# A change to a kernel

A Trainium2 kernel in raw Bass. Each change is traced through the code before it is run; then its result is given, and at the end why.

## The inputs

From the reference program:

~~~python
kernel_name = 'mk_early_fusion_d2_tok_img1024_r4_6b12f5'
~~~

The reference program's inputs, by name, type and shape:

~~~text
x: float32 [64, 3, 96, 96]
txt: float32 [64, 77, 256]
L0_tok_W: float32 [768, 256]
L0_tok_b: float32 [256]
L0_attn_W1: float32 [256, 512]
L0_attn_b1: float32 [512]
L0_attn_W2: float32 [256, 512]
L0_attn_b2: float32 [512]
L0_attn_conv_w: float32 [512, 4]
L0_attn_conv_b: float32 [512]
L0_attn_A_log: float32 [512, 16]
L0_attn_x_proj_w: float32 [512, 96]
L0_attn_dt_proj_w: float32 [64, 512]
L0_attn_dt_proj_b: float32 [512]
L0_attn_D_skip: float32 [512]
L0_attn_Wo: float32 [512, 256]
L0_attn_bo: float32 [256]
L0_ffn_Wq: float32 [256, 1024]
L0_ffn_bq: float32 [1024]
L0_ffn_Wk: float32 [256, 1024]
L0_ffn_bk: float32 [1024]
L0_ffn_Wv: float32 [256, 1024]
L0_ffn_bv: float32 [1024]
L0_ffn_Wr: float32 [256, 16]
L0_ffn_br: float32 [16]
L0_ffn_Wo: float32 [256, 256]
L0_ffn_bo: float32 [256]
L1_attn_Wq: float32 [256, 1024]
L1_attn_Wk: float32 [256, 256]
L1_attn_Wv: float32 [256, 256]
L1_attn_Wo: float32 [1024, 256]
L1_ffn_w_router: float32 [256, 8]
L1_ffn_wi: float32 [8, 256, 1024]
L1_ffn_wo: float32 [8, 1024, 256]
~~~

## The kernel

This version passes the check below. Parts that the changes do not touch are left out, as marked.

~~~python
from contextlib import ExitStack
import concourse.bass as bass
from concourse import mybir
ALU = mybir.AluOpType
ACT = mybir.ActivationFunctionType
AX_X = mybir.AxisListType.X
F32 = mybir.dt.float32
BF16 = mybir.dt.bfloat16
I32 = mybir.dt.int32
U32 = mybir.dt.uint32
P = 128
SAMPLES = 64
# ... lines 13 to 15 left out
T = IMG + TXT
D = 256
KD = D // P
QUAD = 4
NQ = SAMPLES // QUAD
C = QUAD * T
KTOK = 768 // P
INNER = 512
J = INNER // P
# ... lines 25 to 34 left out
    def sb(self, name, shape, dt=F32):
        return self.ctx.enter_context(self.nc.sbuf_tensor(self.prefix + name, shape, dt))
    def ps(self, name, shape, dt=F32):
        return self.ctx.enter_context(self.nc.psum_tensor(self.prefix + name, shape, dt))
    def sem(self, name):
        self.semaphores.append(self.ctx.enter_context(self.nc.semaphore(self.prefix + name)))
        return self.semaphores[-1]
def layer_norm_stats(e, tile, stats, mv, veps, sem, base, spare):
    for s in range(QUAD):
        ins = e.bn_stats(stats[0:T, s, :], tile[0:T, s, :])
    ins.then_inc(sem, 1)
    e.wait_ge(sem, base + 1)
    e.memset(spare, 0.0)
    for s in range(QUAD):
        ins = e.bn_aggr(mv[0:T, s, :], stats[0:T, s, :])
    ins.then_inc(sem, 1)
    e.wait_ge(sem, base + 2)
    e.tensor_scalar(veps[0:T, :], mv[0:T, :, 1], EPS, None, ALU.add).then_inc(sem, 1)
def mixer_phase(nc, io, idf, h_out):
    with ExitStack() as ctx:
        m = Memory(nc, ctx, "m_")
        tokw = m.sb("tokw", [P, KTOK, D])
# ... lines 57 to 60 left out
        wo = m.sb("wo", [P, J, D])
        cols = m.sb("cols", [P, COLS])
        brow = m.sb("brow", [1, 2, D])
# ... lines 64 to 68 left out
        fresh = m.sb("fresh", [P, QUAD, D])
        h = m.sb("h", [P, QUAD, D])
# ... lines 71 to 75 left out
        stats = m.sb("stats", [P, QUAD, 6])
        mv = m.sb("mv", [P, QUAD, 2])
        spare = m.sb("spare", [1, 1])
        veps = m.sb("veps", [P, QUAD])
        rstd = m.sb("rstd", [P, QUAD])
        xn = m.sb("xn", [P, QUAD, D])
        xnt = m.sb("xnt", [P, KD, C])
# ... lines 83 to 92 left out
        py = m.ps("py", [P, J, 512])
# ... lines 94 to 96 left out
        weights = m.sem("weights")
# ... lines 98 to 102 left out
        consts = m.sem("consts")
# ... lines 104 to 111 left out
        d_xn = m.sem("d_xn")
# ... lines 113 to 136 left out
        def during(q):
            if not isinstance(q, int):
# ... lines 139 to 141 left out
            return q * (PRE + POST) + (3 + PRE - POST) - (3 if q == NQ - 1 else 0)
        def use(q, k):
            at = q - (2 if k in (TOK, XT, XT + 1) else 1)
            if isinstance(at, int) and at == -2:
                return (TOK, XT, XT + 1).index(k)
            if isinstance(at, int) and at < 1:
                return during(at) + k
            late = isinstance(at, int) and at == NQ - 2 and k > TOK
            return during(at) + (POST + k - (1 if late else 0))
        def out_use(q, r):
            if isinstance(q, int) and q == NQ - 1:
                return during(NQ - 1) + POST + r
# ... lines 154 to 156 left out
        def _(sp):
            sp.dma_start(tokw[:], io["tokw"].rearrange("(k p) n -> p k n", p=P)).then_inc(weights, 16)
            sp.dma_start(w1[:], io["w1"].rearrange("(k p) n -> p k n", p=P)).then_inc(weights, 16)
            sp.dma_start(w2[:], io["w2"].rearrange("(k p) n -> p k n", p=P)).then_inc(weights, 16)
            sp.dma_start(xpw[:], io["xpw"].rearrange("(k p) n -> p k n", p=P)).then_inc(weights, 16)
            sp.dma_start(dtw[:], io["dtw"]).then_inc(weights, 16)
            sp.dma_start(wo[:], io["wo0"].rearrange("(k p) n -> p k n", p=P)).then_inc(weights, 16)
            sp.dma_start(cols[:], io["cols"]).then_inc(weights, 16)
            sp.dma_start(brow[:], io["brow"][:, 0:2, :]).then_inc(weights, 16)
            def quad_of(tensor, q):
                return tensor[bass.ds(q * QUAD, QUAD), :, :].rearrange("s t d -> t s d")
            def load(q):
                if not first(q):
                    sp.wait_ge(proj, use(q - 1, TOK) + 1)
                sp.dma_start(patches[:], io["patches"][bass.ds(q, 1), :, :, :].rearrange("q p k n -> p (q k) n"))\
                    .then_inc(patch_in, 16)
                if not first(q):
                    sp.wait_ge(kept, 16 * q)
                    sp.wait_ge(d_xn, q)
                sp.dma_start(fresh[IMG:T, :, :], quad_of(io["txt"], q)).then_inc(text_in, 16)
            def keep(q):
# ... lines 178 to 187 left out
            load(0)
            for q in (0, 1):
                keep(q)
                load(q + 1)
            fetch(0)
            keep(2)
            load(3)
            with sp.Fori(1, NQ - 3) as q:
                store(q - 1)
                fetch(q)
                keep(q + 2)
                load(q + 3)
            for q in range(NQ - 3, NQ):
                store(q - 1)
                fetch(q)
                if q + 2 < NQ:
                    keep(q + 2)
            store(NQ - 1)
            sp.wait_ge(stored, 16 * NQ)
        @block.gpsimd
        def _(pool):
            pool.memset(ones[:], 1.0).then_inc(consts, 1)
            pool.memset(half[:], -0.5).then_inc(consts, 1)
            pool.memset(sel[:], 0.0).then_inc(consts, 1)
            for b in (0, 1):
                pool.memset(da[b][:, :, :, 0:1], 0.0).then_inc(consts, 1)
            pool.memset(upad[:, :, :, 0:TAPS - 1], 0.0).then_inc(consts, 1)
            pool.wait_ge(consts, 6)
            for a in range(3):
                part = sel[32 * a:32 * a + 32, :, :]
                pool.affine_select(out=part, in_=part, compare_op=ALU.not_equal, fill=1.0, base=0,
                                   pattern=[[-1, 2 * NS], [0, P]], channel_multiplier=1).then_inc(consts, 1)
            def pre_a(slot, q):
                if slot == 11:
                    pool.wait_ge(d_ln, q * 3 + 3)
                    pool.tensor_tensor(rstd[0:T, :], veps[0:T, :], half[0:T, :], ALU.pow).then_inc(g_rstd, 1)
# ... lines 224 to 236 left out
        def _(act):
            act.wait_ge(weights, 128)
# ... lines 239 to 242 left out
            act.wait_ge(consts, 9)
            act.preload_act_table_set("natural_log_exp_and_others")
            def pre_a(slot, q):
                if slot == 15:
                    act.wait_ge(proj, use(q, XT) + KD)
                    for k in range(KD):
                        act.activation(xnt[:, k, :], pp[(XT + k) % 2][:, 0:C], ACT.Copy).then_inc(a_xnt, 1)
# ... lines 250 to 292 left out
            def rows(n, q, b):
# ... lines 294 to 310 left out
            def step(n, q, b, more):
                ahead(rows, n, 2, q, b, more)
                ahead(decays, n, 1, q, b, more)
            def start():
                for n in range(2):
                    rows(n, 0, 0)
# ... lines 317 to 319 left out
        def _(dve):
            dve.wait_ge(weights, 128)
            dve.wait_ge(consts, 9)
            def pre_a(slot, q):
                if slot == 9:
# ... lines 325 to 331 left out
                    layer_norm_stats(dve, fresh, stats, mv, veps, d_ln, q * 3, spare[:])
                if slot == 12:
                    dve.wait_ge(g_rstd, q + 1)
                    for s in range(QUAD):
                        ins = dve.tensor_scalar(xn[0:T, s, :], fresh[0:T, s, :], mv[0:T, s, 0:1], rstd[0:T, s:s + 1],
                                                ALU.subtract, ALU.mult)
                    ins.then_inc(d_xn, 1)
# ... lines 339 to 412 left out
        def _(pe):
            pe.wait_ge(weights, 128)
            pe.wait_ge(consts, 9)
            def pre_a(slot, q):
                if slot == 7:
# ... lines 418 to 420 left out
                    for a in (0, 1):
                        out = pp[TOK % 2][:, a * D:(a + 1) * D]
                        for k in range(KTOK):
                            pe.matmul(out, patches[:, k, a * P:(a + 1) * P], tokw[:, k, :], start=(k == 0), stop=False)
                        ins = pe.matmul(out, ones[:, :], brow[:, 0, :], start=False, stop=True)
                    ins.then_inc(proj, 1)
                if slot == 13:
                    pe.wait_ge(d_xn, q + 1)
                    for k in range(KD):
# ... lines 430 to 433 left out
                        for s in range(QUAD):
                            ins = pe.transpose(pp[(XT + k) % 2][:, s * T:(s + 1) * T], xn[0:T, s, k * P:(k + 1) * P],
                                               idf[0:T, 0:T])
                        ins.then_inc(proj, 1)
            def pre_b(slot, q, b):
# ... lines 439 to 461 left out
                if slot in (10, 11):
                    for j in (2 * slot - 20, 2 * slot - 19):
                        if j == 0:
                            if not (isinstance(q, int) and q == NQ - 1):
# ... lines 466 to 473 left out
            def project(at, w, j):
                for k in range(KD):
                    ins = pe.matmul(pp[(at + j) % 2][:, 0:C], w[:, k, j * P:(j + 1) * P], xnt[:, k, :],
                                    start=(k == 0), stop=(k == KD - 1))
                ins.then_inc(proj, 1)
            def rows(n, q, b):
# ... lines 480 to 485 left out
            def step(n, q, b, more):
                ahead(rows, n, 3, q, b, more)
# ... lines 488 to 499 left out
            def output(q, b, r):
                if r == 0:
                    pe.wait_ge(d_yg, q * 2 + 2)
                    if isinstance(q, int) and q == NQ - 1:
                        pe.wait_ge(d_h, 2 * q)
                    elif isinstance(q, int) and q == NQ - 2:
                        pe.wait_ge(a_dt, NQ * J)
                    else:
                        pe.wait_ge(a_xnt, (q + 3) * KD)
                for a in (0, 1):
                    out = pp[r][0:T, a * D:(a + 1) * D]
                    for j in range(J):
                        pe.matmul(out, u[b][:, j, 2 * r + a, :], wo[:, j, :], start=(j == 0), stop=False)
                    ins = pe.matmul(out, ones[:, 0:T], brow[:, 1, :], start=False, stop=True)
                ins.then_inc(proj, 1)
            def start():
                for n in range(3):
                    rows(n, 0, 0)
# ... lines 518 to 520 left out
def first(q):
    return isinstance(q, int) and q == 0
def one(q):
    return isinstance(q, int) and q == 1
# ... lines 525 to 529 left out
def run_quads(eng, pre_b, pre_a, step, start):
    def slots(slot, q, b):
        if not isinstance(q, int) or -1 <= q < NQ - 1:
            pre_b(slot, q + 1, 1 - b)
        if not isinstance(q, int) or q < NQ - 2:
            pre_a(slot, q + 2)
    def quad(q, b):
        for n in range(NS):
            step(n, q, b, not (isinstance(q, int) and q == NQ - 1))
            slots(n, q, b)
    for q in (-2, -1):
        for slot in range(NS):
            slots(slot, q, q % 2)
    start()
    quad(0, 0)
    with eng.Fori(0, (NQ - 4) // 2) as i:
        quad(2 * i + 1, 1)
        quad(2 * i + 2, 0)
    for q in range(NQ - 3, NQ):
        quad(q, q % 2)
def make_identity(nc, idf):
    with ExitStack() as ctx:
        made = ctx.enter_context(nc.semaphore("identity_made"))
        block = ctx.enter_context(nc.Block())
        @block.gpsimd
        def _(pool):
            pool.memset(idf[:], 0.0).then_inc(made, 1)
            pool.wait_ge(made, 1)
            pool.affine_select(out=idf[:], in_=idf[:], compare_op=ALU.not_equal, fill=1.0, base=0,
                               pattern=[[-1, P]], channel_multiplier=1).then_inc(made, 1)
            pool.wait_ge(made, 2)
    return [made]
def in_steps(eng, stages, items, lead, unroll=4, base=0):
    tail = max(lag for lag, _ in stages)
    def step(i, t):
        for lag, work in stages:
            if not isinstance(i, int) or 0 <= i - lag < items:
                work(i + (base - lag), (t - lag) % unroll)
    for i in range(lead):
        step(i, i % unroll)
    with eng.Fori(0, (items - lead) // unroll) as m:
        for t in range(unroll):
            step(unroll * m + (lead + t), t)
    for i in range(items, items + tail):
        step(i, i % unroll)
def wait(eng, sem, value):
    if not isinstance(value, int) or value > 0:
# ... lines 577 to 583 stand in the diff
        self.veps = [m.sb(f"nveps{b}", [P, QUAD]) for b in (0, 1)]
        self.rstd = [m.sb(f"nrstd{b}", [P, QUAD]) for b in (0, 1)]
# ... lines 586 to 595 stand in the diff
        self.d_xn = m.sem("nd_xn")
        self.t_xt = m.sem("nt_xt")
        self.a_xt = m.sem("na_xt")
        self.t_lg = m.sem("nt_lg")
        self.d_lg = m.sem("nd_lg")
    def xt_out(self, q, t, k):
        return self.xnt[:, k, bass.ds(q * C, C)]
    def source(self, b):
# ... lines 604 to 613 stand in the diff
        pool.memset(self.ones[:], 1.0).then_inc(self.made, 1)
        pool.wait_ge(self.made, 2)
        def power(q, t):
            b = t % 2
            pool.wait_ge(self.d_st, q * 3 + 3)
            pool.tensor_tensor(self.rstd[b][0:T, :], self.veps[b][0:T, :], self.half[0:T, :], ALU.pow)\
                .then_inc(self.g_rstd, 1)
        in_steps(pool, [(0, power)], NQ, 4)
    def vector(self, dve):
# ... lines 623 to 647 stand in the diff
        def turn(q, t):
            b = t % 2
            pe.wait_ge(self.d_xn, q + 1)
            wait(pe, self.a_xt, (q - 1) * KD)
            for k in range(KD):
                for s in range(QUAD):
                    ins = pe.transpose(self.pt[b][:, k, s * T:(s + 1) * T], self.xn[b][0:T, s, k * P:(k + 1) * P],
                                       idf[0:T, 0:T])
            ins.then_inc(self.t_xt, 1)
            if self.sums is not None:
                wait(pe, self.d_lg, q - 1)
                for k in range(KD):
                    for s in range(QUAD):
                        ins = pe.matmul(self.sums[b][:, k, s:s + 1], self.xn[b][0:T, s, k * P:(k + 1) * P],
# ... lines 662 to 670 stand in the diff
                    .then_inc(self.a_xt, 1)
        in_steps(act, [(0, empty)], NQ, 4)
HEADS = 16
ACTIVE = 4
DH = 64
HEAD_W = 3 * DH
KB = KD + 1
def routed_phase(nc, io, idf, h_in, h_out):
    with ExitStack() as ctx:
        m = Memory(nc, ctx, "r_")
        xnt = m.sb("xnt", [P, KD, SAMPLES * T])
        wqkv = m.sb("wqkv", [P, KB, HEADS, HEAD_W])
        wr = m.sb("wr", [P, KD, HEADS])
        wo = m.sb("wo", [P, KD, D])
        br = m.sb("br", [SAMPLES, HEADS])
        brow = m.sb("brow", [1, D])
        xs = m.sb("xs", [P, KD, SAMPLES])
        ones = m.sb("ones", [P, P])
        picks = m.sb("picks", [P, SAMPLES, 2 * ACTIVE])
        heads = m.sb("heads", [P, SAMPLES, ACTIVE], I32)
        weights = m.sem("weights")
        consts = m.sem("consts")
        with ExitStack() as inner:
            n = Memory(nc, inner, "rn_")
            pt = [n.ps(f"pt{b}", [P, KD, 512]) for b in (0, 1)]
            sums = [n.ps(f"sums{b}", [P, KD, QUAD]) for b in (0, 1)]
            norm = Norm(n, xnt, pt, sums, lambda q: xs[:, :, bass.ds(q * QUAD, QUAD)])
# ... lines 698 to 711 stand in the diff
                pool.memset(wqkv[:, KD, :, :], 0.0).then_inc(consts, 1)
                pool.memset(ones[:], 1.0).then_inc(consts, 1)
# ... lines 714 to 719 stand in the diff
                norm.tensor(pe, idf)
            @block.vector
            def _(dve):
                norm.vector(dve)
        with ExitStack() as inner:
            n = Memory(nc, inner, "rr_")
            route(nc, n, inner, idf, xs, wr, br, ones, picks, heads, weights)
        with ExitStack() as inner:
            n = Memory(nc, inner, "ra_")
            routed_attention(nc, n, inner, idf, xnt, wqkv, wo, brow, ones, picks, heads, h_in, h_out)
def route(nc, m, ctx, idf, xs, wr, br, ones, picks, heads, weights):
    S = SAMPLES
    lg = m.sb("lg", [S, HEADS])
    top = m.sb("top", [S, 8])
    neg = m.sb("neg", [S, 2])
    ex = m.sb("ex", [S, HEADS])
    tot = m.sb("tot", [S, 4])
    dist = m.sb("dist", [S, HEADS])
    best = m.sb("best", [S, 8])
    index = m.sb("index", [S, 8], U32)
    ev = m.sb("ev", [S, ACTIVE + 1])
    pick = m.sb("pick", [S, 2 * ACTIVE])
    spread = m.sb("spread", [S, S, 2 * ACTIVE])
    pl = m.ps("pl", [P, 512])
    pp = m.ps("pp", [P, 512])
    t_l = m.sem("t_l")
    t_p = m.sem("t_p")
    d = m.sem("d")
    a = m.sem("a")
    block = ctx.enter_context(nc.Block())
    @block.tensor
    def _(pe):
        pe.wait_ge(weights, 6 * 16)
        for k in range(KD):
            ins = pe.matmul(pl[0:S, 0:HEADS], xs[:, k, :], wr[:, k, :], start=(k == 0), stop=(k == KD - 1))
        ins.then_inc(t_l, 1)
        pe.wait_ge(d, 13)
        pe.matmul(pp[:, :], ones[0:S, :], spread[:].rearrange("p s k -> p (s k)"), start=True, stop=True)\
            .then_inc(t_p, 1)
    @block.scalar
# ... lines 760 to 767 left out
    def _(dve):
# ... lines 769 to 774 left out
        dve.wait_ge(weights, 6 * 16)
        then(dve.scalar_tensor_tensor(out=lg[:], in0=pl[0:S, 0:HEADS], scalar=1.0 / T, in1=br[:],
# ... lines 777 to 796 left out
def routed_attention(nc, m, ctx, idf, xnt, wqkv, wo, brow, ones, picks, heads, h_in, h_out):
# ... lines 798 to 809 left out
    h = [m.sb(f"h{b}", [P, D]) for b in range(4)]
# ... lines 811 to 836 left out
    loaded = [m.sem(f"loaded{b}") for b in range(4)]
# ... lines 838 to 843 left out
    def _(sp):
        def load(s, t):
            if not isinstance(s, int):
# ... lines 847 to 849 left out
            sp.dma_start(h[t][0:T, :], h_in[bass.ds(s, 1), :, :].rearrange("s t d -> (s t) d")).then_inc(loaded[t], 16)
        def store(s, t):
            sp.wait_ge(d_h, s + 1)
            sp.dma_start(h_out[bass.ds(s, 1), :, :].rearrange("s t d -> (s t) d"), h[t][0:T, :]).then_inc(stored[t], 16)
        in_steps(sp, [(O, load), (OUT + 1, store)], N, LEAD)
# ... lines 855 to 857 left out
    def _(pool):
        for b in range(4):
            pool.memset(v[b][:, :, DH:], 1.0).then_inc(g_one, 1)
        def current(s, t):
            wait(pool, t_qkv, (s - 1) * 2)
            pool.tensor_copy(xcur[t % 2][:], xnt[:, :, bass.ds(s * T, T)]).then_inc(g_x, 1)
        in_steps(pool, [(SEL, current)], N, LEAD)
    @block.scalar
    def _(act):
        act.wait_ge(g_one, 4)
        def project(s, t):
# ... lines 869 to 873 left out
            act.activation(v[t][0:T, :, 0:DH], pv[0:T, 0:D].rearrange("p (a d) -> p a d", a=A), ACT.Copy)\
                .then_inc(a_v, 1)
        def weights(s, t):
# ... lines 877 to 888 left out
        in_steps(act, [(OT, out_turned), (TR, turned), (SC, weights), (QKV, project)], N, LEAD)
    @block.vector
    def _(dve):
        def select(s, t):
            wait(dve, t_qkv, (s - 1) * 2)
            for a in range(A):
                head = dve.value_load(heads[0:1, bass.ds(s, 1), a:a + 1].rearrange("p s a -> p (s a)"), min_val=0, max_val=HEADS - 1)
                ins = dve.tensor_scalar(wsel[t % 2][:, :, :, a, :],
                                        wqkv[:, :, bass.ds(head, 1), :].rearrange("p k h (x d) -> p k (h x) d", x=3),
                                        picks[:, bass.ds(s, 1), a:a + 1].rearrange("p s a -> p (s a)"), None, ALU.mult)
# ... lines 899 to 917 left out
        def residual(s, t):
            if isinstance(s, int):
                dve.wait_ge(loaded[t], 16 * (s // 4 + 1))
            else:
                dve.wait_ge(loaded[t], (s - t) * 4 + 16)
            dve.wait_ge(t_out, s + 1)
            dve.tensor_tensor(h[t][0:T, :], h[t][0:T, :], pout[0:T, 0:D], ALU.add).then_inc(d_h, 1)
        in_steps(dve, [(OUT, residual), (O, normal), (SC, shift), (SEL, select)], N, LEAD)
    @block.tensor
    def _(pe):
        pe.wait_ge(g_one, 4)
        def project(s, t):
# ... lines 930 to 943 left out
            pe.matmul(pv[0:T, 0:D], ones[0:1, 0:T], part[0:1, KD, :], start=True, stop=False)
            for k in range(KD):
                ins = pe.matmul(pv[0:T, 0:D], x[:, k, :], part[:, k, :], start=False, stop=(k == KD - 1))
            ins.then_inc(t_qkv, 1)
        def scores(s, t):
            pe.wait_ge(a_qk, s + 1)
            wait(pe, d_sh, s)
            for a in range(A):
                rows = slice(DH * (a % 2), DH * (a % 2) + DH)
                ins = pe.matmul(psc[0:T, a % 2, (a // 2) * T:(a // 2 + 1) * T], qk[t % 2][rows, a // 2, :], qk[t % 2][rows, 2 + a // 2, :],
# ... lines 954 to 976 left out
        def output(s, t):
            pe.wait_ge(a_ot, s + 1)
            wait(pe, d_h, s)
            for k in range(KD):
                pe.matmul(pout[0:T, 0:D], ot[t % 2][:, k, :], wo[:, k, :], start=(k == 0), stop=False)
            pe.matmul(pout[0:T, 0:D], ones[0:1, 0:T], brow[:], start=False, stop=True).then_inc(t_out, 1)
        in_steps(pe, [(OUT, output), (OT, turn_out), (O, weighted), (TR, turn_weights), (SC, scores), (QKV, project)],
# ... lines 984 to 987 left out
def grouped_phase(nc, io, idf, h_in, h_out):
    with ExitStack() as ctx:
        m = Memory(nc, ctx, "g_")
        xnt = m.sb("xnt", [P, KD, SAMPLES * T])
        with ExitStack() as inner:
            n = Memory(nc, inner, "gn_")
            pt = [n.ps(f"pt{b}", [P, KD, 512]) for b in (0, 1)]
            norm = Norm(n, xnt, pt)
            block = inner.enter_context(nc.Block())
            @block.sync
            def _(sp):
                norm.sync(sp, h_in)
            @block.gpsimd
            def _(pool):
                norm.gpsimd(pool)
            @block.scalar
            def _(act):
                norm.scalar(act)
            @block.tensor
            def _(pe):
                norm.tensor(pe, idf)
            @block.vector
            def _(dve):
                norm.vector(dve)
        with ExitStack() as inner:
            grouped_attention(nc, Memory(nc, inner, "ga_"), inner, io, idf, xnt, h_in, h_out)
def grouped_attention(nc, m, ctx, io, idf, xnt, h_in, h_out):
# ... lines 1015 to 1017 left out
    wo = m.sb("wo", [P, HEADS // 2, D])
# ... lines 1019 to 1036 left out
    h = [m.sb(f"h{b}", [P, D]) for b in range(4)]
# ... lines 1038 to 1044 left out
    weights = m.sem("weights")
# ... lines 1046 to 1069 left out
    loaded = [m.sem(f"loaded{b}") for b in range(4)]
# ... lines 1071 to 1077 left out
    def _(sp):
        for tile, name in ((wq, "gwq"), (wk, "gwk"), (wv, "gwv"), (wo, "gwo")):
            flat = tile[:].rearrange({4: "p k n c -> p k (n c)", 5: "p k r a c -> p k (r a c)"}.get(len(tile.shape), "p k n -> p k n")) \
                if len(tile.shape) > 3 else tile[:]
            sp.dma_start(flat, io[name].rearrange("(k p) n -> p k n", p=P)).then_inc(weights, 16)
        sp.dma_start(cos[:], io["cos"]).then_inc(weights, 16)
        sp.dma_start(sin[:], io["sin"]).then_inc(weights, 16)
        def load(s, t):
            if not isinstance(s, int):
# ... lines 1087 to 1089 left out
            sp.dma_start(h[t % 4][0:T, :], h_in[bass.ds(s, 1), :, :].rearrange("s t d -> (s t) d"))\
                .then_inc(loaded[t % 4], 16)
        def store(s, t):
            sp.wait_ge(d_h, s + 1)
            sp.dma_start(h_out[bass.ds(s, 1), :, :].rearrange("s t d -> (s t) d"), h[t % 4][0:T, :])\
                .then_inc(stored[t % 4], 16)
        in_steps(sp, [(CORE, load), (OUT + 1, store)], N, LEAD, UNROLL)
# ... lines 1097 to 1099 left out
    def _(pool):
# ... lines 1101 to 1124 left out
        def current(s, t):
            wait(pool, t_v, s - 1)
            pool.tensor_copy(xcur[t % 2][:], xnt[:, :, bass.ds(s * T, T)]).then_inc(g_x, 1)
        in_steps(pool, [(1, rotate_keys), (1, rotate_queries), (CORE - 1, current)], N, LEAD, UNROLL)
    @block.scalar
    def _(act):
# ... lines 1131 to 1136 left out
        def place_keys(p, t):
# ... lines 1138 to 1141 left out
            for g in range(KV):
                rows = slice(32 * g, 32 * g + 32)
                for a in (0, 1):
                    ins = act.activation(keys[t // QUAD][rows, a, :, g, :], turned_k[rows, a, :, :], ACT.Copy)
# ... lines 1146 to 1166 left out
        in_steps(act, [(CORE, values), (CORE, weigh(0)), (LATE, turned(3)), (2, place_keys), (CORE, weigh(1)), (CORE, turned(0)),
# ... lines 1168 to 1170 left out
    def _(dve):
        dve.wait_ge(weights, 96)
# ... lines 1173 to 1209 left out
        def residual(s, t):
            if isinstance(s, int):
                dve.wait_ge(loaded[t % 4], 16 * (s // 4 + 1))
            else:
                dve.wait_ge(loaded[t % 4], (s - t % 4) * 4 + 16)
            dve.wait_ge(t_out, s + 1)
            tile = h[t % 4][0:T, :]
            dve.tensor_tensor(tile, tile, pout[0:T, 0:D], ALU.add).then_inc(d_h, 1)
        in_steps(dve, [(0, rope_keys), (CORE, shift(0)), (LATE, normal(2)), (CORE, shift(1)), (OUT, residual),
# ... lines 1219 to 1221 left out
    def _(pe):
        pe.wait_ge(weights, 96)
        pe.wait_ge(g_made, 8)
        def project(w, cols):
            for a in (0, 1):
                for k in range(KD):
                    ins = pe.matmul(pq[a][:, 0:C], w[:, k, a, :], xnt[:, k, cols], start=(k == 0), stop=(k == KD - 1))
            return ins
        def project_keys(p, t):
# ... lines 1231 to 1233 left out
            project(wk, bass.ds(p * T, C)).then_inc(t_k, 1)
        def project_queries(p, t):
# ... lines 1236 to 1239 left out
            project(wq[:, :, r, :, :], bass.ds((p - r) * T, C)).then_inc(t_q, 1)
# ... lines 1241 to 1284 left out
                    c = 4 * x + k
                    ins = pe.transpose(pot[:, k * T:(k + 1) * T], o[t % 2][0:T, 2 * c:2 * c + 2, :].rearrange("p a d -> p (a d)"),
                                       idf[0:T, 0:T])
                ins.then_inc(t_ot, 1)
            return work
        def output(s, t):
            pe.wait_ge(a_ot, s * 2 + 2)
            wait(pe, d_h, s)
            for k in range(HEADS // 2):
                ins = pe.matmul(pout[0:T, 0:D], ot[t % 2][:, k, :], wo[:, k, :], start=(k == 0), stop=(k == HEADS // 2 - 1))
            ins.then_inc(t_out, 1)
        in_steps(pe, [(CORE, project_values), (0, project_keys),
                      (CORE, scores(0)), (LATE, turn_weights(3)), (LATE, weighted(2)), (OUT, output),
                      (CORE, scores(1)), (CORE, turn_weights(0)), (LATE, weighted(3)),
                      (0, project_queries),
                      (CORE, scores(2)), (CORE, turn_weights(1)), (CORE, weighted(0)), (LATE, turn_out(0)),
                      (CORE, scores(3)), (CORE, turn_weights(2)), (CORE, weighted(1)), (LATE, turn_out(1))],
                 N, LEAD, UNROLL)
EXPERTS = 8
FFN = 1024
CAP = 128
GROUPS = 8
IN_GROUP = SAMPLES // GROUPS
HALF_GROUPS = GROUPS // 2
CHUNK = HALF_GROUPS * CAP
CHUNKS = 2 * EXPERTS
SLOTS = CHUNKS * CHUNK
SPARE = SLOTS
class RouterNorm(Norm):
    def __init__(self, m, pt, plg, wr, logits, x_out):
        xt = [m.sb(f"rxt{b}", [P, KD, C]) for b in (0, 1)]
        super().__init__(m, xt, pt, plg, None)
        self.wr, self.all_logits, self.x_out = wr, logits, x_out
        self.written = [m.sem(f"written{b}") for b in (0, 1)]
        self.wr_in = m.sem("wr_in")
    def xt_out(self, q, t, k):
        return self.xnt[t % 2][:, k, :]
    def kept(self, q):
        return self.all_logits[0:T, bass.ds(q * QUAD, QUAD), :]
    def source(self, b):
# ... lines 1325 to 1340 stand in the diff
        pe.wait_ge(self.wr_in, 16)
        def turn(q, t):
            b = t % 2
            pe.wait_ge(self.d_xn, q + 1)
            wait(pe, self.a_xt, (q - 1) * KD)
            for k in range(KD):
                for s in range(QUAD):
                    ins = pe.transpose(self.pt[b][:, k, s * T:(s + 1) * T], self.xn[b][0:T, s, k * P:(k + 1) * P],
                                       idf[0:T, 0:T])
            ins.then_inc(self.t_xt, 1)
        def logits(q, t):
            b = t % 2
            pe.wait_ge(self.a_xt, q * KD + KD)
            wait(pe, self.d_lg, q - 1)
            for s in range(QUAD):
                for k in range(KD):
                    ins = pe.matmul(self.sums[b][0:T, s, :], self.xnt[b][:, k, s * T:(s + 1) * T], self.wr[:, k, :],
                                    start=(k == 0), stop=(k == KD - 1))
            ins.then_inc(self.t_lg, 1)
        in_steps(pe, [(1, logits), (0, turn)], NQ, 4)
def expert_phase(nc, io, idf, h_in, out, x_dram, places, answers):
    with ExitStack() as ctx:
        m = Memory(nc, ctx, "e_")
        logits = m.sb("logits", [P, SAMPLES, EXPERTS])
        gates = m.sb("gates", [P, 2, SAMPLES])
        put = m.sb("put", [P, SAMPLES, 2], I32)
        get = m.sb("get", [P, SAMPLES, 2], I32)
# ... lines 1368 to 1374 stand in the diff
            zeroed = n.sem("zeroed")
            cleared = n.sem("cleared")
            block = inner.enter_context(nc.Block())
            @block.sync
# ... lines 1379 to 1395 stand in the diff
            @block.vector
            def _(dve):
                dve.memset(zero[:], 0.0).then_inc(zeroed, 1)
                norm.vector(dve)
        with ExitStack() as inner:
            choose(nc, Memory(nc, inner, "ec_"), inner, logits, gates, put, get)
        with ExitStack() as inner:
            experts(nc, Memory(nc, inner, "ex_"), inner, io, idf, gates, put, get, h_in, out, x_dram, places, answers)
def choose(nc, m, ctx, logits, gates, put, get):
    S, E = SAMPLES, EXPERTS
    FULL = [P, S, E]
    shifted = m.sb("shifted", FULL)
    probs = m.sb("probs", FULL)
    left = m.sb("left", FULL)
    rank = m.sb("rank", FULL)
    order = m.sb("order", FULL, I32)
    orderf = m.sb("orderf", FULL)
    base = m.sb("base", FULL, I32)
    basef = m.sb("basef", FULL)
    spare = m.sb("spare", [P, 2, S], I32)
    sparef = m.sb("sparef", [P, 2, S])
    small = m.sb("small", [P, 8, S])
    mask = [m.sb(f"mask{k}", FULL, BF16) for k in (0, 1)]
    upto = m.sb("upto", [P, T], BF16)
    every = m.sb("every", [P, T], BF16)
    before = m.sb("before", [P, 2, GROUPS, IN_GROUP + 1, E])
    pos = m.sb("pos", FULL)
    work = m.sb("work", FULL)
    keep = m.sb("keep", [P, 2, S])
    row = m.sb("row", [P, 2, S])
    pc = [m.ps(f"pc{k}", [P, 512]) for k in (0, 1)]
    pa = [m.ps(f"pa{k}", [P, 512]) for k in (0, 1)]
    d = m.sem("d")
    g = m.sem("g")
    a = m.sem("a")
    masks = m.sem("masks")
    t_c = m.sem("t_c")
    block = ctx.enter_context(nc.Block())
    @block.gpsimd
    def _(pool):
        pool.iota(order[:], [[0, S], [-1, E]], base=E, channel_multiplier=0).then_inc(g, 1)
        for half in (0, 1):
            part = base[:, half * S // 2:(half + 1) * S // 2, :]
            pool.iota(part, [[CAP, HALF_GROUPS], [0, IN_GROUP], [CHUNK, E]], base=half * EXPERTS * CHUNK - 1,
                      channel_multiplier=0).then_inc(g, 1)
        pool.iota(spare[:], [[P * S, 2], [P, S]], base=SPARE, channel_multiplier=1).then_inc(g, 1)
# ... lines 1442 to 1459 left out
    def _(dve):
# ... lines 1461 to 1471 left out
        then(dve.tensor_copy(sparef[:], spare[:]))
# ... lines 1473 to 1492 left out
        for k in (0, 1):
            dve.wait_ge(t_c, k + 1)
            sums = pa[k][0:T, :].rearrange("p (g s e) -> p g s e", g=GROUPS, s=IN_GROUP)
            for s in range(IN_GROUP):
                then(dve.tensor_tensor(before[0:T, k, :, s + 1, :], before[0:T, k, :, s, :], sums[:, :, s, :], ALU.add))
# ... lines 1498 to 1504 left out
            then(dve.tensor_reduce(keep[0:T, k, :], work[full], AX_X, ALU.add))
# ... lines 1506 to 1508 left out
            then(dve.tensor_tensor(gates[0:T, k, :], small[0:T, 4 + k, :], keep[0:T, k, :], ALU.mult))
            S2 = S // 2
            then(dve.tensor_copy(get[0:T, 0:S2, k], row[0:T, k, 0:S2]))
            then(dve.scalar_tensor_tensor(out=small[0:T, 6, S2:S], in0=keep[0:T, k, S2:S], scalar=-float(SLOTS // 2),
                                          in1=row[0:T, k, S2:S], op0=ALU.mult, op1=ALU.add))
            then(dve.tensor_copy(get[0:T, S2:S, k], small[0:T, 6, S2:S]))
            then(dve.tensor_scalar(keep[0:T, k, :], keep[0:T, k, :], -1.0, 1.0, ALU.mult, ALU.add))
            then(dve.tensor_tensor(keep[0:T, k, :], keep[0:T, k, :], sparef[0:T, k, :], ALU.mult))
            then(dve.tensor_tensor(put[0:T, :, k], row[0:T, k, :], keep[0:T, k, :], ALU.add))
def experts(nc, m, ctx, io, idf, gates, put, get, h_in, out, x_dram, places, answers):
    FT = FFN // P
    wi = [m.sb(f"wi{b}", [P, KD, FFN]) for b in (0, 1)]
    wo = [m.sb(f"wo{b}", [P, FT, D]) for b in (0, 1)]
    tok = [m.sb(f"tok{b}", [P, HALF_GROUPS, D]) for b in (0, 1)]
    xt = [m.sb(f"xt{b}", [P, KD, CHUNK]) for b in (0, 1)]
    hid = [m.sb(f"hid{b}", [P, FT, CHUNK]) for b in (0, 1)]
    ans = [m.sb(f"ans{b}", [P, HALF_GROUPS, D]) for b in (0, 1)]
    index = [m.sb(f"index{b}", [P, QUAD, 2], I32) for b in (0, 1)]
    index2 = [m.sb(f"index2{b}", [P, QUAD, 2], I32) for b in (0, 1)]
    x = [m.sb(f"x{b}", [P, QUAD, D]) for b in (0, 1)]
    h = [m.sb(f"h{b}", [P, QUAD, D]) for b in (0, 1)]
    got = [m.sb(f"got{b}", [P, QUAD, 2, D]) for b in (0, 1)]
    pt = m.ps("pt", [P, KD, 512])
    pu = [m.ps(f"pu{b}", [P, 512]) for b in (0, 1)]
    pd = [m.ps(f"pd{b}", [P, 2, D]) for b in (0, 1)]
# ... lines 1534 to 1539 left out
    loaded = [m.sem(f"loaded{b}") for b in (0, 1)]
# ... lines 1541 to 1552 left out
    HALF = NQ // 2
    block = ctx.enter_context(nc.Block())
    def slot_uses(q, t, each):
        return (q - t % 2) * (each // 2) if not isinstance(q, int) else each * (q // 2)
    def quad_of(tensor, q):
        return tensor[bass.ds(q * QUAD, QUAD), :, :].rearrange("s t d -> t s d")
    @block.gpsimd
    def _(pool):
# ... lines 1561 to 1565 left out
        def take(q, t):
# ... lines 1567 to 1570 left out
            pool.tensor_copy(index[b][0:T, :, :], put[0:T, bass.ds(q * QUAD, QUAD), :]).then_inc(g_put, 1)
        def send(q, t):
# ... lines 1573 to 1576 left out
            for s in range(QUAD):
                for k in (0, 1):
                    pool.indirect_dma_start(out=places[:, :], in_=x[b][0:T, s, :], in_offset=None,
                                            out_offset=bass.IndirectOffsetOnAxis(ap=index[b][0:T, s, k:k + 1], axis=0))\
                        .then_inc(sent[b], 16)
        in_steps(pool, [(0, take), (1, send)], NQ, 4, 2)
        def fetch_from(source):
            def work(q, t):
                b = t % 2
                if isinstance(q, int) and q % HALF == 0:
# ... lines 1587 to 1590 left out
                pool.dma_start(h[b][0:T, :, :], quad_of(h_in, q)).then_inc(back[b], 16)
                pool.tensor_copy(index2[b][0:T, :, :], get[0:T, bass.ds(q * QUAD, QUAD), :]).then_inc(g_get, 1)
                pool.wait_ge(g_get, q + 1)
                met(3, q)
                for s in range(QUAD):
                    for k in (0, 1):
                        pool.indirect_dma_start(out=got[b][0:T, s, k, :], out_offset=None, in_=source[:, :],
                                                in_offset=bass.IndirectOffsetOnAxis(ap=index2[b][0:T, s, k:k + 1], axis=0))\
                            .then_inc(back[b], 16)
            return work
        def write(q, t):
# ... lines 1602 to 1604 left out
        for half in (0, 1):
            in_steps(pool, [(0, fetch_from(answers[half])), (1, write)], HALF, 4, 2, base=half * HALF)
        for b in (0, 1):
            pool.wait_ge(done[b], 16 * NQ // 2)
    @block.sync
    def _(sp):
        def chunk(c, t):
            b = t % 2
            if isinstance(c, int) and c % EXPERTS == 0:
# ... lines 1614 to 1616 left out
            e = c % EXPERTS if isinstance(c, int) else c - half_start[0]
            sp.dma_start(wi[b][:], io["ewi"][bass.ds(e, 1), :, :].rearrange("e (k p) f -> p (e k) f", p=P)).then_inc(loaded[b], 16)
            sp.dma_start(wo[b][:], io["ewo"][bass.ds(e, 1), :, :].rearrange("e (k p) n -> p (e k) n", p=P)).then_inc(loaded[b], 16)
            sp.dma_start(tok[b][:], places[bass.ds(c * CHUNK, CHUNK), :].rearrange("(g p) d -> p g d", p=P))\
                .then_inc(loaded[b], 16)
        def keep(c, t):
# ... lines 1623 to 1625 left out
            sp.dma_start(answers[half_start[0] // EXPERTS][bass.ds(e * CHUNK, CHUNK), :].rearrange("(g p) d -> p g d", p=P), ans[b][:])\
                .then_inc(kept[b], 16)
        half_start = [0]
        for half in (0, 1):
            half_start[0] = half * EXPERTS
            in_steps(sp, [(0, chunk), (2, keep)], EXPERTS, 4, 2, base=half * EXPERTS)
        for b in (0, 1):
            sp.wait_ge(kept[b], 16 * CHUNKS // 2)
    def halves(eng, stages, second=()):
        for half in (0, 1):
            in_steps(eng, stages + (list(second) if half else []), EXPERTS, 4, 2, base=half * EXPERTS)
    @block.scalar
    def _(act):
        def empty(c, t):
            act.wait_ge(t_t, c + 1)
            for k in range(KD):
                act.activation(xt[t % 2][:, k, :], pt[:, k, :], ACT.Copy).then_inc(a_t, 1)
# ... lines 1643 to 1648 left out
    def _(dve):
        def answer(c, t):
            b = t % 2
            for r in (0, 1):
                dve.wait_ge(t_d, c * 2 + (r + 1))
                if r == 0:
                    wait(dve, kept[b], 16 * (c // 2) if isinstance(c, int) else (c - b) * 8)
                dve.tensor_copy(ans[b][:, 2 * r:2 * r + 2, :], pd[r][:]).then_inc(d_a, 1)
        def combine(q, t):
            b = t % 2
            dve.wait_ge(back[b], slot_uses(q, t, MOVES + 16) + MOVES + 16)
            for k in (0, 1):
                for s in range(QUAD):
# ... lines 1662 to 1664 left out
                    dve.scalar_tensor_tensor(out=tile, in0=got[b][0:T, s, k, :],
                                             scalar=gates[0:T, k, bass.ds(q * QUAD + s, 1)], in1=tile,
# ... lines 1667 to 1670 left out
        in_steps(dve, [(0, combine)], HALF, 4, 2, base=HALF)
    @block.tensor
    def _(pe):
        def turn(c, t):
            b = t % 2
            if isinstance(c, int):
                pe.wait_ge(loaded[b], 48 * (c // 2 + 1))
            else:
                pe.wait_ge(loaded[b], (c - b) * 24 + 48)
            wait(pe, a_t, c * 2)
            for k in range(KD):
                for g in range(HALF_GROUPS):
                    ins = pe.transpose(pt[:, k, g * P:(g + 1) * P], tok[b][:, g, k * P:(k + 1) * P], idf[:, :])
# ... lines 1684 to 1693 left out
        def down(c, t):
            b = t % 2
            pe.wait_ge(a_u, c * FT + FT)
            for r in (0, 1):
                wait(pe, d_a, (c - 1) * 2 + (r + 1))
                for g in (2 * r, 2 * r + 1):
                    for f in range(FT):
                        ins = pe.matmul(pd[r][:, g % 2, :], hid[b][:, f, g * P:(g + 1) * P], wo[b][:, f, :],
# ... lines 1702 to 1711 left out
def build(nc, io, out, scratch, rows):
    with ExitStack() as ctx:
        idf = ctx.enter_context(nc.sbuf_tensor("idf", [P, P], F32))
        used = make_identity(nc, idf)
        used = used + mixer_phase(nc, io, idf, scratch[0])
        clear_semaphores(nc, used)
        routed_phase(nc, io, idf, scratch[0], scratch[1])
        grouped_phase(nc, io, idf, scratch[1], scratch[2])
        expert_phase(nc, io, idf, scratch[2], out, *rows)
def kernel(**inputs):
# ... lines 1722 to 1731 left out
    data = {
# ... lines 1733 to 1740 left out
        "brow": _np.concatenate([a["L0_tok_b"], a["L0_attn_bo"], a["L0_ffn_bo"]]).reshape(1, 3, 256),
    }
    data["rwqkv"] = _np.stack([a["L0_ffn_W" + w].reshape(256, 16, 64) for w in "qkv"], axis=2).reshape(256, 16, 192)
    data["rbias"] = _np.stack([a["L0_ffn_b" + w].reshape(16, 64) for w in "qkv"], axis=1).reshape(1, 16, 192)
    data["rwr"] = a["L0_ffn_Wr"]
    data["rwo"] = a["L0_ffn_Wo"]
    data["rbr"] = _np.broadcast_to(a["L0_ffn_br"], (64, 16))
# ... lines 1748 to 1756 left out
    arrays, io = {}, {}
    for name, v in data.items():
        v = _np.ascontiguousarray(v)
        arrays[f"in_{name}"] = v
        io[name] = nc.dram_tensor(f"in_{name}", v.shape, _mybir.dt.from_np(v.dtype), kind="ExternalInput").ap()
    out = nc.dram_tensor("out_h", (64, 113, 256), _mybir.dt.float32, kind="ExternalOutput").ap()
    scratch = [nc.dram_tensor(f"h{i}", (64, 113, 256), _mybir.dt.float32, kind="Internal").ap() for i in range(3)]
    rows = [nc.dram_tensor("normal", (64, 113, 256), _mybir.dt.float32, kind="Internal").ap(),
            nc.dram_tensor("places", (SLOTS + 2 * P * SAMPLES, 256), _mybir.dt.float32, kind="Internal").ap(),
            [nc.dram_tensor(f"answers{i}", (SLOTS // 2, 256), _mybir.dt.float32, kind="Internal").ap() for i in (0, 1)]]
    build(nc, io, out, scratch, rows)
    r = _run(nc, [arrays], core_ids=[0])
    return r.results[0]["out_h"]
~~~

## The check

Each version is built for the chip and then run in the instruction-level simulator with its race detector on. The run must end, and the outputs must be finite and agree with the reference within bounds. A version can fail by a data race, a semaphore race, a deadlock, NaN or inf, wrong values, a read of memory that it has not written, or a refusal by the build. The simulator fills memory that was never written with NaN and refuses most reads of bytes that still belong to an earlier tile.

## Change 1, to the kernel above

~~~diff
--- before.py
+++ after.py
@@ -577,7 +577,7 @@
         eng.wait_ge(sem, value)
 class Norm:
     def __init__(self, m, xnt, pt, sums=None, kept=None):
-        self.h = [m.sb(f"nh{b}", [P, QUAD, D]) for b in (0, 1)]
+        self.h = [m.sb(f"nh{b}", [P, QUAD, D]) for b in range(4)]
         self.xn = [m.sb(f"nxn{b}", [P, QUAD, D]) for b in (0, 1)]
         self.stats = m.sb("nstats", [P, QUAD, 6])
         self.mv = [m.sb(f"nmv{b}", [P, QUAD, 2]) for b in (0, 1)]
@@ -586,10 +586,10 @@
         self.spare = m.sb("nspare", [1, 1])
         self.half = m.sb("nhalf", [P, QUAD])
         self.ones = m.sb("nones", [P, 1])
-        self.xnt, self.pt, self.sums = xnt, pt, sums
+        self.xnt, self.pt, self.sums, self.written = xnt, pt, sums, None
         if kept is not None:
             self.kept = kept
-        self.loaded = [m.sem(f"nloaded{b}") for b in (0, 1)]
+        self.loaded = [m.sem(f"nloaded{b}") for b in range(4)]
         self.made = m.sem("nmade")
         self.d_st = m.sem("nd_st")
         self.g_rstd = m.sem("ng_rstd")
@@ -604,10 +604,9 @@
         return self.sums[b][:]
     def sync(self, sp, h_in):
         def load(q, t):
-            b = t % 2
-            wait(sp, self.d_xn, q - 1)
-            sp.dma_start(self.h[b][0:T, :, :], h_in[bass.ds(q * QUAD, QUAD), :, :].rearrange("s t d -> t s d"))\
-                .then_inc(self.loaded[b], 16)
+            wait(sp, self.d_xn, q - 3)
+            sp.dma_start(self.h[t][0:T, :, :], h_in[bass.ds(q * QUAD, QUAD), :, :].rearrange("s t d -> t s d"))\
+                .then_inc(self.loaded[t], 16)
         in_steps(sp, [(0, load)], NQ, 4)
     def gpsimd(self, pool):
         pool.memset(self.half[:], -0.5).then_inc(self.made, 1)
@@ -623,25 +622,27 @@
         def stats(q, t):
             b = t % 2
             if isinstance(q, int):
-                dve.wait_ge(self.loaded[b], 16 * (q // 2 + 1))
+                dve.wait_ge(self.loaded[t], 16 * (q // 4 + 1))
             else:
-                dve.wait_ge(self.loaded[b], (q - b) * 8 + 16)
-            layer_norm_stats(dve, self.h[b], self.stats, self.mv[b], self.veps[b], self.d_st, q * 3, self.spare[:])
+                dve.wait_ge(self.loaded[t], (q - t) * 4 + 16)
+            layer_norm_stats(dve, self.h[t], self.stats, self.mv[b], self.veps[b], self.d_st, q * 3, self.spare[:])
         def normal(q, t):
             b = t % 2
             dve.wait_ge(self.g_rstd, q + 1)
             wait(dve, self.t_xt, q - 1)
             if self.sums is not None:
                 wait(dve, self.t_lg, q - 1)
+            if self.written is not None:
+                wait(dve, self.written[b], 16 * (q // 2) if isinstance(q, int) else (q - b) * 8)
             for s in range(QUAD):
-                ins = dve.tensor_scalar(self.xn[b][0:T, s, :], self.h[b][0:T, s, :], self.mv[b][0:T, s, 0:1],
+                ins = dve.tensor_scalar(self.xn[b][0:T, s, :], self.h[t][0:T, s, :], self.mv[b][0:T, s, 0:1],
                                         self.rstd[b][0:T, s:s + 1], ALU.subtract, ALU.mult)
             ins.then_inc(self.d_xn, 1)
         def keep(q, t):
             b = t % 2
             dve.wait_ge(self.t_lg, q + 1)
             dve.tensor_scalar(self.kept(q), self.source(b), 1.0, None, ALU.mult).then_inc(self.d_lg, 1)
-        stages = [(2, keep)] if self.sums is not None else []
+        stages = [(3, keep)] if self.sums is not None else []
         in_steps(dve, stages + [(1, normal), (0, stats)], NQ, 4)
     def tensor(self, pe, idf):
         pe.wait_ge(self.made, 2)
@@ -662,9 +663,11 @@
                                         self.ones[0:T, :], start=True, stop=True)
                 ins.then_inc(self.t_lg, 1)
         in_steps(pe, [(0, turn)], NQ, 4)
-    def scalar(self, act, xs=None):
+    def scalar(self, act, beside=None):
         def empty(q, t):
             b = t % 2
+            if beside is not None:
+                beside(q)
             act.wait_ge(self.t_xt, q + 1)
             for k in range(KD):
                 act.activation(self.xt_out(q, t, k), self.pt[b][:, k, 0:C], ACT.Copy)\
@@ -698,14 +701,6 @@
             block = inner.enter_context(nc.Block())
             @block.sync
             def _(sp):
-                sp.dma_start(wqkv[:, 0:KD, :, :], io["rwqkv"].rearrange("(k p) h d -> p k (h d)", p=P))\
-                    .then_inc(weights, 16)
-                sp.dma_start(wr[:], io["rwr"].rearrange("(k p) h -> p k h", p=P)).then_inc(weights, 16)
-                sp.dma_start(wo[:], io["rwo"].rearrange("(k p) n -> p k n", p=P)).then_inc(weights, 16)
-                sp.dma_start(br[:], io["rbr"]).then_inc(weights, 16)
-                sp.dma_start(brow[:], io["brow"][:, 2, :]).then_inc(weights, 16)
-                sp.wait_ge(consts, 2)
-                sp.dma_start(wqkv[0:1, KD, :, :], io["rbias"]).then_inc(weights, 16)
                 norm.sync(sp, h_in)
             @block.gpsimd
             def _(pool):
@@ -714,6 +709,14 @@
                 norm.gpsimd(pool)
             @block.scalar
             def _(act):
+                act.dma_start(wqkv[:, 0:KD, :, :], io["rwqkv"].rearrange("(k p) h d -> p k (h d)", p=P))\
+                    .then_inc(weights, 16)
+                act.dma_start(wr[:], io["rwr"].rearrange("(k p) h -> p k h", p=P)).then_inc(weights, 16)
+                act.dma_start(wo[:], io["rwo"].rearrange("(k p) n -> p k n", p=P)).then_inc(weights, 16)
+                act.dma_start(br[:], io["rbr"]).then_inc(weights, 16)
+                act.dma_start(brow[:], io["brow"][:, 2, :]).then_inc(weights, 16)
+                act.wait_ge(consts, 2)
+                act.dma_start(wqkv[0:1, KD, :, :], io["rbias"]).then_inc(weights, 16)
                 norm.scalar(act)
             @block.tensor
             def _(pe):
@@ -1325,16 +1328,15 @@
         return self.sums[b][0:T, :, :]
     def sync_and_write(self, sp, h_in):
         def load(q, t):
-            b = t % 2
-            wait(sp, self.d_xn, q - 1)
-            sp.dma_start(self.h[b][0:T, :, :], h_in[bass.ds(q * QUAD, QUAD), :, :].rearrange("s t d -> t s d"))\
-                .then_inc(self.loaded[b], 16)
+            wait(sp, self.d_xn, q - 3)
+            sp.dma_start(self.h[t][0:T, :, :], h_in[bass.ds(q * QUAD, QUAD), :, :].rearrange("s t d -> t s d"))\
+                .then_inc(self.loaded[t], 16)
         def write(q, t):
             b = t % 2
             sp.wait_ge(self.d_xn, q + 1)
             sp.dma_start(self.x_out[bass.ds(q * QUAD, QUAD), :, :].rearrange("s t d -> t s d"), self.xn[b][0:T, :, :])\
                 .then_inc(self.written[b], 16)
-        in_steps(sp, [(0, load), (1, write)], NQ, 4)
+        in_steps(sp, [(0, load), (2, write)], NQ, 4)
         for b in (0, 1):
             sp.wait_ge(self.written[b], 16 * (NQ // 2))
     def tensor(self, pe, idf):
@@ -1368,7 +1370,7 @@
         with ExitStack() as inner:
             n = Memory(nc, inner, "en_")
             wr = n.sb("wr", [P, KD, EXPERTS])
-            zero = n.sb("zero", [P, SLOTS * D // P // 4])
+            zero = n.sb("zero", [P, CHUNK * D // P])
             pt = [n.ps(f"pt{b}", [P, KD, 512]) for b in (0, 1)]
             plg = [n.ps(f"plg{b}", [P, QUAD, EXPERTS]) for b in (0, 1)]
             norm = RouterNorm(n, pt, plg, wr, logits, x_dram)
@@ -1379,17 +1381,17 @@
             def _(sp):
                 sp.dma_start(wr[:], io["ewr"].rearrange("(k p) n -> p k n", p=P)).then_inc(norm.wr_in, 16)
                 norm.sync_and_write(sp, h_in)
-                sp.wait_ge(cleared, 16 * 4)
+                sp.wait_ge(cleared, 16 * CHUNKS)
             @block.gpsimd
             def _(pool):
                 norm.gpsimd(pool)
             @block.scalar
             def _(act):
                 act.wait_ge(zeroed, 1)
-                rows = places[0:SLOTS, :].rearrange("(a p r) d -> a p (r d)", a=4, p=P)
-                for a in range(4):
-                    act.dma_start(rows[a], zero[:]).then_inc(cleared, 16)
-                norm.scalar(act)
+                def clear(q):
+                    act.dma_start(places[bass.ds(q * CHUNK, CHUNK), :].rearrange("(p r) d -> p (r d)", p=P), zero[:])\
+                        .then_inc(cleared, 16)
+                norm.scalar(act, clear)
             @block.tensor
             def _(pe):
                 norm.tensor(pe, idf)
~~~

### Trace

1. The hunks, in order.
- `Norm.h`: two tiles become four, each [128, 4, 256] fp32.
- `self.written = None` is added, and `loaded` becomes four semaphores.
- `Norm.sync`: slot `t`, wait `d_xn >= q - 3`.
- `Norm.vector`: `loaded[t]` counts, `h[t]`, a new wait on `written[b]` in `normal`, and `keep` lag 2 becomes 3 (`t_lg`, `d_lg`, PSUM `sums[b]`).
- `scalar` gains a `beside` hook.
- Routed phase: six weight DMAs and `wait_ge(consts, 2)` move from SP to ACT.
- `sync_and_write`: load as in `Norm.sync`, `write` lag 1 becomes 2.
- `zero` shrinks to [128, 1024].
- Clearing of `places`: 16 DMAs inside `empty`, and `cleared` waits for 256.

2. `in_steps(eng, stages, 16, 4)`: steps 0 to 3 are static with `t = i % 4`. The loop runs 3 trips over i = 4m+4+t, which is 4 to 15. Tail steps follow from 16. Each stage gets q = i − lag and slot (t − lag) % 4 = q % 4. With lag 3, dynamic i = 4 gives q = 1, so no item is negative. Within a step the stages are issued in list order.

3. Four `h` slots. Load q overwrites `h[q % 4]`, last read by `normal(q-4)`, whose increment brings `d_xn` to q − 3. The wait is `wait(sp, self.d_xn, q - 3)`: q = 0..3 skip it, q = 4 needs 1, q = 15 needs 12. `stats(q-4)` reads the tile earlier, and `normal(q-4)` follows it through `d_st` and `g_rstd`. On the reader side, q = 0 needs 16, q = 5 (t = 1) needs 4·4+16 = 32, and q = 15 (t = 3) needs 12·4+16 = 64, which equal 16·(q//4+1). The next load on a slot cannot be issued before `normal` has consumed the previous one, so each semaphore has one DMA in flight. The growth is 8 KiB per partition, which is small. This hunk holds.

4. `keep` at lag 3, routed phase, where `sums` is set. DVE step i issues `keep(i-3)`, `normal(i-1)`, `stats(i)`. The waits are:
- `keep(q)`: `dve.wait_ge(self.t_lg, q + 1)`, then increments `d_lg` to q + 1.
- `normal(q)`: `t_xt >= q - 1` and `t_lg >= q - 1`.
- PE `turn(q)`: `d_xn >= q + 1`, transposes, `wait(pe, self.d_lg, q - 1)`, matmuls into `sums[b]`, then `t_lg` reaches q + 1.

Can DVE block on `t_lg` while PE blocks on a later `d_lg`? `turn(q)` needs `keep(q-2)`, issued at DVE step q + 1. `normal(q)` is in the same step q + 1, after `keep(q-2)`. So `d_xn >= q + 1` already comes after that `keep` is issued.

5. Trips by hand.
- Steps 0 to 2: `stats(0)`; `normal(0)`, `stats(1)`; `normal(1)` with skipped waits, `stats(2)`. PE runs `turn(0)` and `turn(1)` without a `d_lg` wait, so `t_lg` = 2.
- Step 3: `keep(0)` needs `t_lg >= 1`, met, and `d_lg` = 1. `normal(2)` needs `t_lg >= 1`. `turn(2)` needs `d_lg >= 1`, met.
- Step 9: `keep(6)` needs `turn(6)`, which needs `normal(6)` (step 7) and `keep(4)` (step 7).
- Step 16: `keep(13)`, `normal(15)`. `turn(15)` needs `d_lg >= 14`, given by `keep(13)`. Steps 17 and 18 run `keep(14)` and `keep(15)`.

No cycle forms. `sums[b]` is rewritten by `turn(q)` only after `keep(q-2)` has completed, by the `d_lg` wait. The Trainium skill, page "PSUM — Partial Sum Buffer", requires two engines to be kept apart per bank and quadrant; the addresses of `sums` and their waits on PE are unchanged.

6. `keep` at lag 3, expert phase. PE step i issues `logits(i-1)` and then `turn(i)`. `logits(q)` waits for `a_xt >= 2q + 2` and `d_lg >= q - 1`. So `turn(i)` sits behind `keep(i-3)`, issued at DVE step i. `keep(i-3)` needs `logits(i-3)`, at PE step i − 2, which needs `keep(i-5)` at DVE step i − 2. `normal(q)` at DVE step q + 1 needs `logits(q-2)` at PE step q − 1. That needs `turn(q-2)`, hence `normal(q-2)`, and `keep(q-4)` at DVE step q − 1. Every dependency of DVE leads back to an earlier DVE step. At the end, `logits(15)` needs `keep(13)` at step 16, and `keep(15)` at step 18 needs `t_lg` = 16, which is reached.

7. The new `written` wait. `RouterNorm.__init__` sets `self.written` after `super().__init__`, so the list survives the `None`. `normal(q)` overwrites `xn[b]`, last read by the DMA of `write(q-2)`. It waits for 16·(q//2): q = 0 and 1 skip, q = 2 needs 16, dynamic q = 3 needs (3−1)·8 = 16, q = 14 needs 112, static q = 15 needs 112. These count exactly the writes q − 2, q − 4, … on slot b. The old protection ran through `d_xn >= q - 1` on SP, and this direct wait now covers the buffer.

8. Does `write` at lag 2 deadlock with that wait? SP step i issues `load(i)`, needing `normal(i-4)`, then `write(i-2)`, needing `normal(i-2)`. `write(q-2)` is at SP step q. `normal(q-2)` at DVE step q − 1 follows `stats(q-2)`, fed by `load(q-2)`, and needs `write(q-4)` at SP step q − 2. `stats(i)` needs `load(i)`, issued after `write(i-3)`, which needs `normal(i-3)` at DVE step i − 2. All of these are earlier. For a semaphore race: `write(q)` is issued only after `normal(q)`, which waited for `write(q-2)` to complete, so one DMA per `written[b]` is in flight. The final count is 8·16 = 128 = `16 * (NQ // 2)`.

9. Weight DMAs on ACT. The Trainium skill, page "DMA: Bandwidth & Descriptors", states that ACT issues plain hardware-generated DMAs as SP does; none of the six transposes, and the operands are the same as before. The `rbias` write into `wqkv[0:1, KD]` still follows the pool memset through `act.wait_ge(consts, 2)`, which moved with the block. Pool issues both memsets before `norm.gpsimd`, without waits. `weights` still totals 96, awaited by PE and DVE in `route`. `wqkv`, `wo` and `brow` are read two blocks later, after those waits.

10. Clearing `places`. CHUNK = 4·128 = 512 rows, and 512·256/128 = 1024 elements per partition, matching `zero`. `(p r) d -> p (r d)` gives r = 4 and 1024 contiguous elements. NQ = 64/4 = 16 = CHUNKS, so q = 0..15 covers rows 0 to 8191 = SLOTS, in disjoint ranges. `act.wait_ge(zeroed, 1)` precedes the first read of `zero`. `cleared` is awaited only at the full 256, on SP, before the block ends. A dynamic DRAM offset on ACT's queue is new; it is the same `bass.ds(q * …)` form that ACT's loop already evaluates in `xt_out` for other phases. The other callers pass no `beside`.

11. Weighing. No cycle, miscount or unguarded overwrite was found in the printed lines. The riskiest new access is DVE's rewrite of `xn[b]` while SP's DMA may still read it, closed by `wait(dve, self.written[b], ...)`. Next is the deeper `h` ring, closed by `wait(sp, self.d_xn, q - 3)`. The remaining doubt is the build of register-addressed DMAs inside ACT's loop. The forecast is that the version passes.

Verdict before the run: it passes the check (chance of passing: 85 in 100).

### Result

The version passed the check.

## Why change 1 passed

A near version failed with a data race:

~~~text
RaceCondition: Single-core race (core 0)
WRITE(en_nxn0) without proper synchronization with prior op READ(en_nxn0) that updates en_written0 to 16, but this WRITE only waited on en_written0 >= 0. The prior op is SDMA packets on HWDGE queue of SP (qSPDynamicHW) engines 0 (#387 on engine 0).
Prior Instruction I-14211 :  SP DMACopy wait:S[en_nd_xn]>=1 out=[dt.float32@normal_set:[[256, 113], [28928, 4], [1, 256]]] in=[dt.float32@en_nxn0_set:[[1024, 113], [256, 4], [1, 256]]] queue=qSPDynamicHW mode=Copy oob_is_err=True cce_op=AluOpType.bypass single_packet=False ant_dge_precooked=True  update:S[en_written0]+=16
[cut]
~~~

From that version to this one:

~~~diff
--- before.py
+++ after.py
@@ -587,5 +587,5 @@
         self.half = m.sb("nhalf", [P, QUAD])
         self.ones = m.sb("nones", [P, 1])
-        self.xnt, self.pt, self.sums = xnt, pt, sums
+        self.xnt, self.pt, self.sums, self.written = xnt, pt, sums, None
         if kept is not None:
             self.kept = kept
@@ -633,4 +633,6 @@
             if self.sums is not None:
                 wait(dve, self.t_lg, q - 1)
+            if self.written is not None:
+                wait(dve, self.written[b], 16 * (q // 2) if isinstance(q, int) else (q - b) * 8)
             for s in range(QUAD):
                 ins = dve.tensor_scalar(self.xn[b][0:T, s, :], self.h[t][0:T, s, :], self.mv[b][0:T, s, 0:1],
@@ -1335,5 +1337,5 @@
             sp.dma_start(self.x_out[bass.ds(q * QUAD, QUAD), :, :].rearrange("s t d -> t s d"), self.xn[b][0:T, :, :])\
                 .then_inc(self.written[b], 16)
-        in_steps(sp, [(0, load), (3, write)], NQ, 4)
+        in_steps(sp, [(0, load), (2, write)], NQ, 4)
         for b in (0, 1):
             sp.wait_ge(self.written[b], 16 * (NQ // 2))
~~~

The riskiest place is `xn[b]` in the expert phase. SP's DMA in `write(q)` reads it, and DVE's `normal(q + 2)` overwrites it. The message names that pair: a write of `en_nxn0` against the read by I-14211, which raises `en_written0` to 16, with the write having waited only for 0. In the near version `normal` had no wait on that semaphore. The rule comes from the message and from the Trainium skill, page "DMA: Bandwidth & Descriptors": only the full increment of 16 says that a DMA has finished.

`wait(dve, self.written[b], 16 * (q // 2) if isinstance(q, int) else (q - b) * 8)` closes it. For q = 2 it needs 16, the completion of `write(0)`; for q = 15 it needs 112, seven writes on slot 1.

The kernel before the change had no such wait. With `(1, write)` and `d_xn >= q - 1`, `load(q + 2)` stood behind `write(q)` on SP's queue, and `normal(q + 2)` waited for that load. That is issue order on one queue together with the wait for the later load, not a wait on `written`.

With `(2, write)`, `write(q - 2)` is issued at SP step q and needs only `normal(q - 2)`, so the new wait forms no cycle. No run of the wait with lag 3 is shown.

On a chip. No chip run of this version is shown, and a pass in the simulator leaves that open.

The trace in hindsight. Step 7 decided it: it named the pair in the message and counted the waits 16, 16, 112, 112 correctly, and step 8 excluded a cycle. One true but weak phrase, in step 10: "`xt_out` for other phases" is called "the same `bass.ds(q * …)` form" as the new DMA; there it offsets an SBUF activation output by `q * C`, not a DRAM address of a DMA, so it closed nothing. The pass settles that doubt from steps 10 and 11: the looped DMA on ACT builds and runs in the simulator. One false sentence, in step 7: it places the old protection of `xn[b]` in `d_xn >= q - 1` on SP, but that wait guarded `h[b]`; for `xn[b]` there was queue order through `load`, together with DVE's wait for that load.

To carry over. When a prefetch ring is deepened or a store's lag is moved, list every buffer that an outgoing DMA reads and find what orders the next overwrite after that DMA, here a wait on its own completion semaphore; then run the stage lags by hand to see that the new wait points to an earlier step.
